# A change to a kernel

A Trainium2 kernel in raw Bass. Each change is traced through the code before it is run; then its result is given, and at the end why.

## The inputs

From the reference program:

~~~python
kernel_name = 'mk_decoder_postln_d1_seqx_r4_19af16'
~~~

The reference program's inputs, by name, type and shape:

~~~text
x: float32 [32, 128, 256]
ctx_2048: float32 [32, 128, 512]
mask_BxS2_fk1: float32 [32, 128]
L0_attn_Wq: float32 [256, 256]
L0_attn_Wk: float32 [256, 256]
L0_attn_Wv: float32 [256, 256]
L0_attn_conv_q: float32 [256, 4]
L0_attn_conv_k: float32 [256, 4]
L0_attn_conv_v: float32 [256, 4]
L0_attn_Wb: float32 [256, 4]
L0_attn_fir_s: float32 [256, 3]
L0_attn_fir_m: float32 [256, 15]
L0_attn_fir_l: float32 [256, 64]
L0_attn_gW1: float32 [5376, 512]
L0_attn_gb1: float32 [512]
L0_attn_gW2: float32 [512, 20]
L0_attn_gb2: float32 [20]
L0_attn_log_tau: float32 [4]
L0_attn_eps_logit: float32 [4, 5]
L0_attn_norm_w: float32 [64]
L0_attn_Wo: float32 [256, 256]
L0_xattn_W_src: float32 [512, 512]
L0_xattn_b_src: float32 [512]
L0_xattn_W_tgt: float32 [256, 256]
L0_xattn_b_tgt: float32 [256]
L0_xattn_W_out: float32 [256, 512]
L0_xattn_b_out: float32 [256]
L0_ffn_w_router: float32 [8, 256]
L0_ffn_wg: float32 [8, 256, 352]
L0_ffn_wu: float32 [8, 256, 352]
L0_ffn_wd: float32 [8, 352, 256]
L0_ffn_wg_s: float32 [256, 352]
L0_ffn_wu_s: float32 [256, 352]
L0_ffn_wd_s: float32 [352, 256]
~~~

## The kernel

This version passes the check below. Parts that the changes do not touch are left out, as marked.

~~~python
import math
import concourse.bass as bass
from concourse import mybir
from contextlib import ExitStack, contextmanager
B, L, D = 32, 128, 256
H, DV = 4, 64
NP = 5
TAPS = 4
FIRS = (3, 15, 64)
CTX = 512
XH, XD = 8, 32
GH = 512
NE, EH = 8, 352
KD = D // 128
BLK = 512
BB = BLK // L
NBLK = B * L // BLK
CB = 32
NC = L // CB
# ... lines 20 to 24 left out
HT = -(-EH // 128)
HR = [min(128, EH - 128 * t) for t in range(HT)]
# ... lines 27 to 32 left out
HK = DV // FC
# ... lines 34 to 60 left out
def staged_pair_loop(eng, count, *stages):
    most = max(lag for _, lag in stages)
    fill = most + most % 2 + 2
    def turn(n):
        for step, lag in stages:
            if 0 <= n - lag < count:
                step((n - lag) // 2, (n - lag) % 2)
    for n in range(fill):
        turn(n)
    with eng.Fori(fill // 2, count // 2) as j:
        for u in range(2):
            for step, lag in stages:
                step(j + (u - lag) // 2, (u - lag) % 2)
    for n in range(count, count + most):
        turn(n)
def overlapped_pairs(eng, count, *steps):
    pairs = count // 2
    first = min(lag for _, _, lag in steps)
    last = max(lag for _, _, lag in steps)
    def turn(j):
        for step, u, lag in steps:
            if 0 <= j - lag < pairs:
# ... lines 83 to 85 left out
    with eng.Fori(last + 1, pairs + first) as j:
        for step, u, lag in steps:
            step(j - lag, u)
    for j in range(pairs + first, pairs + last):
# ... lines 90 to 92 left out
def is_early(j, u, count):
    return isinstance(j, int) and 2 * j + u < count
# ... lines 95 to 97 left out
    def signal(name):
        taken.append(nc.alloc_semaphore(name))
        return taken[-1]
# ... lines 101 to 117 left out
def build_constants(nc, M):
    with signals(nc) as signal, ExitStack() as ctx:
# ... lines 120 to 129 left out
        def _(sp):
# ... lines 131 to 133 left out
            sp.dma_start(norm_w[0:DV, :], M.norm_w_dram).then_inc(loaded, 16)
            sp.dma_start(norm_w[DV:128, :], M.norm_w_dram).then_inc(loaded, 16)
# ... lines 136 to 180 left out
def project(nc, M):
# ... lines 182 to 184 left out
    with signals(nc) as signal, ExitStack() as ctx:
        def sb(name, shape):
            return ctx.enter_context(nc.sbuf_tensor(name, shape, fp32))
# ... lines 188 to 201 left out
        GPART = DV // NBLK
        gsum = sb("gate_rows", [80, GPART, GH])
        gpart = sb("gate_part", [80, 2, GPART, GH])
        psum = ctx.enter_context(nc.psum_tensor("proj_psum", [128, 8, BLK], fp32))
# ... lines 206 to 233 left out
        def _(sp):
# ... lines 235 to 239 left out
            def load_x(j, u):
# ... lines 241 to 247 left out
            pair_loop(sp, NBLK, load_x)
        @block.tensor
        def _(pe):
# ... lines 251 to 259 left out
            def derived(j, u):
# ... lines 261 to 264 left out
                for q in range(BB):
                    tok = slice(q * L, q * L + L)
# ... lines 267 to 274 left out
                for g in range(BB // 2):
                    pe.wait_ge(v_kept, 2 * n + g)
                    for q in (2 * g, 2 * g + 1):
                        for t in range(KD):
                            at = (q % 2) * D + t * 128
                            mm = pe.transpose(psum[:, V_BANK, at:at + 128],
# ... lines 281 to 283 left out
                    for q in (2 * g, 2 * g + 1):
                        for h in range(H):
                            rows = slice((h % 2) * DV, (h % 2) * DV + DV)
                            at = (2 * (q % 2) + h // 2) * L
                            kT = qkv[rows, u, KD + h // 2, q * L:q * L + L]
                            mm = pe.matmul(psum[:, G_BANK + h % 2, at:at + L], kT, kT, start=True, stop=True)
# ... lines 290 to 294 left out
        def _(act):
# ... lines 296 to 329 left out
            def store_qk(j, u):
                act.wait_ge(silu_done, NT * (2 * j + u) + 2 * KD)
                for i, dst in enumerate((M.qT_dram, M.kT_dram)):
                    act.dma_start(dst[:, bass.ds((2 * j + u) * BLK, BLK)].rearrange("(k p) n -> p k n", p=128),
                                  qkv[:, u, KD * i:KD * i + KD, :]).then_inc(qk_stored[u], 16)
            def store_decays(j, u):
                n = 2 * j + u
                act.wait_ge(nd_done, BB * (n + 1))
                for c in range(NC):
                    rows = slice(c * CB, c * CB + CB)
                    act.dma_start(M.nd_dram[bass.ds(BB * n, BB), :, rows, :].rearrange("b h t c -> t (b h) c"),
                                  ndG[rows, u, :, :, rows].rearrange("t b h c -> t (b h) c")).then_inc(nd_stored[u], 16)
                act.dma_start(M.ndg_dram[bass.ds(BB * n, BB)].rearrange("b t n -> t b n"),
                              ndG[:, u, :, :, :].rearrange("t b h c -> t b (h c)")).then_inc(nd_stored[u], 16)
            staged_pair_loop(act, NBLK, (convolved, 0), (store_qk, 0), (small, 1), (store_decays, 2))
            for u in range(2):
                act.wait_ge(qk_stored[u], 32 * (NBLK // 2))
                act.wait_ge(nd_stored[u], 16 * (NC + 1) * (NBLK // 2))
        @block.vector
        def _(dve):
            dve.memset(headsel[:, :], 0.0).then_inc(taps_step, 1)
            dve.wait_ge(taps_step, 1)
            dve.memset(headsel[0:DV, 0:1], 1.0)
            dve.memset(headsel[DV:128, 1:2], 1.0).then_inc(sel_set, 1)
# ... lines 354 to 372 left out
            def decays(j, u):
# ... lines 374 to 395 left out
                dve.wait_ge(nd_stored[u], 16 * (NC + 1) * j)
# ... lines 397 to 437 left out
def invert_and_filter(nc, M):
    NFIR = len(FIRS)
    with signals(nc) as signal, ExitStack() as ctx:
        def sb(name, shape):
            return ctx.enter_context(nc.sbuf_tensor(name, shape, fp32))
        def sem(name):
            return signal(name)
        nd = sb("neg_decay_blocks", [128, NC, CB, CB])
        inv = sb("inverses", [128, NC, CB, CB])
        prod = sb("products", [128, 2, 2, (CB - 1) * (CB - 1)])
        toep = sb("toep", [REACH, 2, NFIR, QUART, TC])
        window = sb("window", [REACH, 2, NQ, B, FC])
        psum = ctx.enter_context(nc.psum_tensor("fir_psum", [128, 2, FC, NQ * B], fp32))
# ... lines 451 to 457 left out
        blank = sem("window_blank")
# ... lines 459 to 464 left out
        def _(sp):
            sp.dma_start(nd[:, :, :, :], M.nd_dram.rearrange("b h (c i) j -> (b h) c i j", i=CB)).then_inc(nd_in, 16)
            sp.wait_ge(blank, 2)
# ... lines 468 to 485 left out
                                 M.value[first:last, chunk, :, :].rearrange("p k b c -> p (k b c)")).then_inc(window_in[u], 16)
            load_window(0, 0)
            load(0, 0)
            load_window(0, 1)
            load(0, 1)
            with sp.Fori(1, NFC // 2) as j:
                for u in range(2):
                    load_window(j, u)
                    load(j, u)
            for g in range(2):
                sp.wait_ge(inv_row[g], CB - 1)
            sp.dma_start(M.inv_dram.rearrange("b h (c i) j -> (b h) c i j", i=CB), inv[:, :, :, :]).then_inc(inv_stored, 16)
            sp.wait_ge(inv_stored, 16)
        @block.gpsimd
        def _(pool):
            pool.memset(toep[:, :, :, :, :], 0.0).then_inc(blank, 1)
            pool.memset(window[:, :, :, :, :], 0.0).then_inc(blank, 1)
        @block.tensor
        def _(pe):
            def filters(j, u):
                n = 2 * j + u
                pe.wait_ge(window_in[u], 16 * NQ * (j + 1))
                pe.wait_ge(fir_kept[u], PIECES * j)
                for w in range(2):
                    pe.wait_ge(toep_in[w], 32 * (n + 1))
                    for c in range(TC):
                        mm = pe.matmul(psum[0:NFIR * QUART, u, TC * w + c, :], toep[:, w, :, :, c].rearrange("p f t -> p (f t)"),
                                       window[:, u, :, :, TC * w + c].rearrange("p q b -> p (q b)"), start=True, stop=True)
                    mm.then_inc(half_done[w], 1)
            pair_loop(pe, NFC, filters)
        @block.scalar
        def _(act):
            def keep(j, u):
                n = 2 * j + u
                act.wait_ge(half_done[1], n + 1)
                for q in range(NQ):
                    for f in range(NFIR):
                        act.activation(M.filtered[q * QUART:(q + 1) * QUART, f, bass.ds(n, 1), :, :].rearrange("p k b c -> p (k b) c"),
                                       psum[f * QUART:(f + 1) * QUART, u, :, q * B:(q + 1) * B].rearrange("p c b -> p b c"),
                                       ACT.Copy).then_inc(fir_kept[u], 1)
            pair_loop(act, NFC, keep)
        @block.vector
        def _(dve):
            dve.memset(inv[:, :, :, :], 0.0).then_inc(inv_set, 1)
            dve.wait_ge(inv_set, 1)
            for c in range(NC):
                ins = dve.memset(inv[:, c, :, :].rearrange("p k i -> p (k i)")[:, 0:CB * CB:CB + 1], 1.0)
            ins.then_inc(inv_set, 1)
            dve.wait_ge(inv_set, 2)
            dve.wait_ge(nd_in, 16)
            for i in range(1, CB):
                for g in range(2):
                    blocks = slice(2 * g, 2 * g + 2)
                    if i > 1:
                        dve.wait_ge(inv_row[g], i - 1)
                    p = prod[:, g, :, 0:i * i].rearrange("p c (k j) -> p c k j", j=i)
                    dve.tensor_tensor(p, inv[:, blocks, 0:i, 0:i], wide(nd[:, blocks, i, 0:i], [128, 2, i, i], 2),
                                      ALU.mult).then_inc(inv_mul[g], 1)
                for g in range(2):
                    blocks = slice(2 * g, 2 * g + 2)
                    dve.wait_ge(inv_mul[g], i)
                    p = prod[:, g, :, 0:i * i].rearrange("p c (k j) -> p c k j", j=i)
                    dve.tensor_reduce(inv[:, blocks, 0:i, i], p, AX.X, ALU.add).then_inc(inv_row[g], 1)
def mix_paths(nc, M):
    P, W, PW = 2, DV * H, 2 * DV * H
    PAIRS = B // P
    with signals(nc) as signal, ExitStack() as ctx:
        def sb(name, shape):
            return ctx.enter_context(nc.sbuf_tensor(name, shape, fp32))
        qT = sb("qT_tiles", [128, KD, P * L])
        kT = sb("kT_tiles", [128, KD, P * L])
        xT = sb("xT_tiles", [128, KD, P * L])
# ... lines 558 to 564 stand in the diff
        sq = sb("path_squares", [128, P, NP, D])
        stat = sb("path_stats", [128, 2, P, NP * H, 4])
        statT = sb("path_statsT", [80, P * L])
        hid = sb("gate_hiddenT", [128, GH // 128, P * L])
        lg = sb("gate_logits", [128, P, H, NP])
        ex = sb("gate_exps", [128, P, NP, H])
        hsum = sb("gate_sums", [128, 4, P, H])
        mean_sq = sb("mixed_mean_squares", [128, 2, P * H])
        mix_r = sb("mixed_inverse_norms", [128, P * H])
        own = sb("own_weighted_value", [128, P, D])
        mixed = sb("mixed", [128, P, D])
        mixT = sb("mixedT", [128, KD, P * L])
        y = sb("residual", [128, P, D])
        bn = sb("ln_stats", [128, P, 6])
        mv = sb("ln_mean_var", [128, P, 2])
        ln_r = sb("ln_inverse_std", [128, P])
        ln_s = sb("ln_shift", [128, P])
        gw1x = sb("gate_w1_x", [128, KD, GH])
        carrier = sb("carrier", [128, 1])
        psum = ctx.enter_context(nc.psum_tensor("mix_psum", [128, 8, 512], fp32))
        EVEN, ODD, CROSS, SOLVE, GATE, TAIL = 0, 1, 2, 4, 5, 7
# ... lines 586 to 592 stand in the diff
        cross_mm = signal("cross_mm")
        rows_mm = signal("solution_rows_mm")
        solved_mm = signal("delta_mm")
        masked = signal("scores_masked")
        cross_kept = signal("cross_kept")
        row_kept = signal("solution_rows_kept")
        rhs_made = signal("rhs_made")
        delta_kept = signal("delta_kept")
        delta_squared = signal("delta_squared")
        paths_squared = signal("paths_squared")
        ssq_made = signal("squares_summed")
        norms_made = signal("norms_made")
        statsT_mm = signal("statsT_mm")
        statT_kept = signal("statT_kept")
        hidden_x_mm = signal("hidden_x_mm")
        hidden_mm = signal("hidden_mm")
        gelu_done = signal("gelu_done")
        logits_mm = signal("logits_mm")
        logits_step = signal("logits_step")
        shifted = signal("logits_shifted")
        exps_done = signal("exps_done")
        probs_step = signal("probs_step")
        probs_done = signal("probs_done")
        own_weighted = signal("own_paths_weighted")
        weighted = signal("paths_weighted")
        mix_step = signal("mix_step")
        mix_summed = signal("mix_summed")
        mix_squared = signal("mix_squared")
        norm_step = signal("mix_norm_step")
        mean_made = signal("mix_mean_squares_made")
        mix_power = signal("mix_power_done")
        mix_scaled = signal("mix_scaled")
        mixT_mm = signal("mixT_mm")
        mixT_kept = signal("mixT_kept")
        output_mm = signal("output_mm")
        ln_step = signal("ln_step")
        residual_kept = signal("residual_kept")
        var_made = signal("ln_var_made")
        ln_power = signal("ln_power_done")
        shift_made = signal("ln_shift_made")
        x1_done = signal("x1_done")
        block = ctx.enter_context(nc.Block())
        def pairs(j, u):
            return bass.ds(P * (2 * j + u), P)
        def tile(j, u, t):
            return P * (2 * j + u) + t
        @block.sync
# ... lines 640 to 657 stand in the diff
                sp.dma_start(xT[:, :, :], M.xT_dram[:, cols].rearrange("(k p) n -> p k n", p=128)).then_inc(gate_in, 16)
            def load_x(j, u):
# ... lines 660 to 670 stand in the diff
                        rows = slice((h % 2) * DV, (h % 2) * DV + DV)
                        at = (2 * t + h // 2) * L
                        cols = slice(t * L, t * L + L)
                        mm = pe.matmul(psum[:, EVEN + h % 2, at:at + L], kT[rows, h // 2, cols], qT[rows, h // 2, cols],
                                       start=True, stop=True)
# ... lines 676 to 681 stand in the diff
                for t in range(P):
                    for h in range(H):
                        at = h * (L - CB)
                        mm = pe.matmul(psum[0:L - CB, CROSS + t, at:at + L - CB], nd[:, t, h, 0:L - CB],
                                       inv[:, t, h, CB:L], start=True, stop=True)
                mm.then_inc(cross_mm, 1)
            def solve_rows(c):
                rows = slice(c * CB, c * CB + CB)
# ... lines 690 to 696 stand in the diff
                    pe.wait_ge(row_kept, NC * i + c)
# ... lines 698 to 704 stand in the diff
            def delta_rows(j, u):
                i = 2 * j + u
                pe.wait_ge(row_kept, NC * (i + 1))
                pe.wait_ge(masked, i + 1)
                for t in range(P):
                    for h in range(H):
                        at = t * W + h * DV
                        mm = pe.matmul(psum[:, DELTA, at:at + DV], att[:, t, h, :], xs[:, u, at:at + DV], start=True, stop=True)
                mm.then_inc(solved_mm, 1)
            def statsT(j, u):
                i = 2 * j + u
                pe.wait_ge(norms_made, i + 1)
                for t in range(P):
                    mm = pe.transpose(psum[0:80, STATT, t * L:t * L + L], stat[:, u, t, :, :].rearrange("p a s -> p (a s)"),
                                      M.ident[:, :])
                mm.then_inc(statsT_mm, 1)
            def hidden_x(m):
                def step(j, u):
                    i = 2 * j + u
                    if m == 0:
                        pe.wait_ge(gate_in, 16 * (i + 1))
                    if m == 0 and not is_early(j, u, 1):
                        pe.wait_ge(gelu_done, 2 * i - 1)
                    if m == 2:
                        pe.wait_ge(gelu_done, 2 * i)
                    at = (m % 2) * P * L
                    for k in range(KD):
                        mm = pe.matmul(psum[:, GATE + m // 2, at:at + P * L], gw1x[:, k, m * 128:m * 128 + 128], xT[:, k, :],
                                       start=(m % 2 == 0 and k == 0), stop=False)
                    mm.then_inc(hidden_x_mm, 1)
                return step
            def hidden_stats(g):
                def step(j, u):
                    i = 2 * j + u
                    if g == 0:
                        pe.wait_ge(statT_kept, i + 1)
                    for m in (2 * g, 2 * g + 1):
                        at = (m % 2) * P * L
                        mm = pe.matmul(psum[:, GATE + g, at:at + P * L], M.gw1s[:, m * 128:m * 128 + 128], statT[:, :],
                                       start=False, stop=(m % 2 == 1))
                    mm.then_inc(hidden_mm, 1)
                return step
            def logits(j, u):
                i = 2 * j + u
                pe.wait_ge(gelu_done, 2 * (i + 1))
                for t in range(P):
                    for m in range(GH // 128):
                        mm = pe.matmul(psum[:, LOGITS, t * H * NP:t * H * NP + H * NP], hid[:, m, t * L:t * L + L],
                                       M.gw2[:, m, :], start=(m == 0), stop=(m == GH // 128 - 1))
                mm.then_inc(logits_mm, 1)
            def mixedT(j, u):
                i = 2 * j + u
                pe.wait_ge(mix_scaled, i + 1)
                pe.wait_ge(residual_kept, i)
                for t in range(P):
                    for k in range(KD):
                        at = k * P * L + t * L
                        mm = pe.transpose(psum[:, TAIL, at:at + L], mixed[:, t, k * 128:k * 128 + 128], M.ident[:, :])
                mm.then_inc(mixT_mm, 1)
            def output(j, u):
                i = 2 * j + u
                pe.wait_ge(mixT_kept, i + 1)
                for t in range(P):
                    for k in range(KD):
                        mm = pe.matmul(psum[:, TAIL, t * D:t * D + D], mixT[:, k, t * L:t * L + L], M.wo[:, k, :],
                                       start=(k == 0), stop=(k == KD - 1))
                mm.then_inc(output_mm, 1)
            pe.wait_ge(gw1x_in, 16)
            staged_pair_loop(pe, PAIRS, (hidden_x(2), 2), (output, 4), (statsT, 2), (solve_rows(2), 1), (hidden_x(3), 2),
                             (hidden_stats(0), 2), (hidden_stats(1), 2), (solve_rows(3), 1), (logits, 2), (hidden_x(0), 1),
                             (delta_rows, 1), (solve_rows(0), 0), (hidden_x(1), 1), (cross_blocks, 0), (scores, 0),
                             (mixedT, 3), (solve_rows(1), 0))
        @block.scalar
        def _(act):
            def square_delta(j, u):
                i = 2 * j + u
                act.wait_ge(delta_kept, i + 1)
                act.activation(sq[:, :, 3, :], delta[:, u, :, :], ACT.Square).then_inc(delta_squared, 1)
# ... lines 783 to 792 stand in the diff
            def keep_rows(c):
                rows = slice(c * CB, c * CB + CB)
                def step(j, u):
                    i = 2 * j + u
                    act.wait_ge(rows_mm, NC * i + c + 1)
                    act.activation(xs[rows, u, :], psum[rows, SOLVE, :], ACT.Copy).then_inc(row_kept, 1)
                return step
            def square_paths(j, u):
                i = 2 * j + u
                act.wait_ge(ssq_made, i)
                for t in range(P):
                    act.activation(sq[:, t, 0:3, :].rearrange("p f (k c) -> p (f k) c", c=FC),
                                   filtered_tile(M, tile(j, u, t)), ACT.Square)
                act.activation(sq[:, :, 4, :].rearrange("p b (k c) -> p b k c", c=FC),
                               M.value[:, :, pairs(j, u), :].rearrange("p k b c -> p b k c"), ACT.Square).then_inc(paths_squared, 1)
            def norms(j, u):
                i = 2 * j + u
                act.wait_ge(ssq_made, i + 1)
                act.activation(stat[:, u, :, :, 3], stat[:, u, :, :, 1], ACT.Sqrt).then_inc(norms_made, 1)
            def copy_stats(j, u):
                i = 2 * j + u
                act.wait_ge(statsT_mm, i + 1)
                act.wait_ge(hidden_mm, 2 * i)
                act.activation(statT[:, :], psum[0:80, STATT, 0:P * L], ACT.Copy).then_inc(statT_kept, 1)
            def gelu(g):
                def step(j, u):
                    i = 2 * j + u
                    act.wait_ge(hidden_mm, 2 * i + g + 1)
                    act.wait_ge(logits_mm, i)
                    for m in (2 * g, 2 * g + 1):
                        at = (m % 2) * P * L
                        a = act.activation(hid[:, m, :], psum[:, GATE + g, at:at + P * L], ACT.Gelu, bias=M.gb1[:, m:m + 1])
                    a.then_inc(gelu_done, 1)
                return step
            def exps(j, u):
                i = 2 * j + u
                act.wait_ge(shifted, i + 1)
                act.wait_ge(weighted, i)
                act.activation(ex[:, :, :, :].rearrange("p b f h -> p b h f"), lg[:, :, :, :], ACT.Exp).then_inc(exps_done, 1)
            def square_mix(j, u):
                i = 2 * j + u
                act.wait_ge(mix_summed, i + 1)
                act.wait_ge(x1_done, i)
                act.activation(y[:, :, :], mixed[:, :, :], ACT.Square).then_inc(mix_squared, 1)
            def copy_mixed(j, u):
                i = 2 * j + u
                act.wait_ge(mixT_mm, i + 1)
                act.wait_ge(output_mm, i)
                act.activation(mixT[:, :, :].rearrange("p k t -> p (k t)"), psum[:, TAIL, :], ACT.Copy).then_inc(mixT_kept, 1)
            def normalize(j, u):
                i = 2 * j + u
                act.wait_ge(shift_made, i + 1)
                for t in range(P):
                    a = act.activation(value_tile(M, tile(j, u, t)), chunks(y[:, t, :]), ACT.Identity, scale=ln_r[:, t:t + 1],
                                       bias=ln_s[:, t:t + 1])
                a.then_inc(x1_done, 1)
            act.wait_ge(blank, 2)
            staged_pair_loop(act, PAIRS, (normalize, 5), (square_mix, 4), (exps, 3), (square_paths, 2), (square_delta, 2),
                             (keep_rows(0), 1), (keep_cross, 1), (copy_mixed, 4), (norms, 2), (keep_rows(1), 1),
                             (copy_stats, 2), (keep_rows(2), 1), (gelu(0), 2), (gelu(1), 2), (keep_rows(3), 1))
        @block.vector
        def _(dve):
            def heads(ap):
                return ap.rearrange("p (h d) -> p h d", d=DV)
            def mask_scores(j, u):
                i = 2 * j + u
                dve.wait_ge(scores_mm, i + 1)
                dve.wait_ge(solved_mm, i)
                dve.tensor_tensor(att[:, :, :, :].rearrange("p u (a b) t -> p b (u a) t", b=2),
                                  psum[:, EVEN:ODD + 1, :].rearrange("p b (a t) -> p b a t", t=L),
                                  wide(wide(M.causal[:, :], [128, 2 * P, L], 1), [128, 2, 2 * P, L], 1),
                                  ALU.mult).then_inc(masked, 1)
            def scale_delta(j, u):
                i = 2 * j + u
                dve.wait_ge(solved_mm, i + 1)
                if not is_early(j, u, 2):
                    dve.wait_ge(mix_summed, i - 1)
                dve.tensor_tensor(heads(delta[:, u, :, :].rearrange("p b w -> p (b w)")), heads(psum[:, DELTA, :]),
                                  wide(M.rq[:, pairs(j, u), :].rearrange("p b h -> p (b h)"), [128, P * H, DV], 2),
                                  ALU.mult).then_inc(delta_kept, 1)
            def path_sums(t):
                def step(j, u):
                    i = 2 * j + u
                    if not is_early(j, u, 2):
# ... lines 877 to 882 left out
            def delta_sums(j, u):
                i = 2 * j + u
                dve.wait_ge(delta_kept, i + 1)
                for s, mag in ((0, False), (2, True)):
                    dve.tensor_reduce(stat[:, u, :, 12:16, s], delta[:, u, :, :].rearrange("p b (h d) -> p b h d", d=DV),
                                      AX.X, ALU.add, apply_absolute_value=mag)
            def square_sums(j, u):
# ... lines 890 to 892 left out
                dve.tensor_reduce(stat[:, u, :, :, 1], sq[:, :, :, :].rearrange("p b f (h d) -> p b (f h) d", d=DV),
# ... lines 894 to 902 left out
                                  wide(wide(M.inv_tau[:, :], [128, H, NP], 2), [128, P, H, NP], 1),
                                  ALU.mult).then_inc(logits_step, 1)
                dve.wait_ge(logits_step, 3 * i + 2)
                dve.tensor_reduce(hsum[:, 0, :, :], lg[:, :, :, :], AX.X, ALU.max).then_inc(logits_step, 1)
                dve.wait_ge(logits_step, 3 * i + 3)
                dve.tensor_tensor(lg[:, :, :, :], lg[:, :, :, :], wide(hsum[:, 0, :, :], [128, P, H, NP], 3),
                                  ALU.subtract).then_inc(shifted, 1)
            def probabilities(j, u):
                i = 2 * j + u
                dve.wait_ge(exps_done, i + 1)
                dve.tensor_reduce(hsum[:, 1, :, :], ex[:, :, :, :].rearrange("p b f h -> p b h f"), AX.X, ALU.add).then_inc(probs_step, 1)
                dve.wait_ge(probs_step, 4 * i + 1)
                dve.reciprocal(hsum[:, 2, :, :], hsum[:, 1, :, :]).then_inc(probs_step, 1)
                dve.wait_ge(probs_step, 4 * i + 2)
                dve.tensor_tensor(hsum[:, 3, :, :], hsum[:, 2, :, :], wide(M.keep[:, :], [128, P, H], 1),
                                  ALU.mult).then_inc(probs_step, 1)
                dve.wait_ge(probs_step, 4 * i + 3)
                dve.tensor_tensor(ex[:, :, :, :], ex[:, :, :, :], wide(hsum[:, 3, :, :], [128, P, NP, H], 2),
                                  ALU.mult).then_inc(probs_step, 1)
                dve.wait_ge(probs_step, 4 * i + 4)
                dve.tensor_tensor(ex[:, :, :, :], ex[:, :, :, :],
                                  wide(M.floor[:, :, :].rearrange("p h f -> p f h"), [128, P, NP, H], 1),
                                  ALU.add).then_inc(probs_done, 1)
            def sum_paths(j, u):
                i = 2 * j + u
                dve.wait_ge(weighted, i + 1)
                dve.wait_ge(mixT_mm, i)
                for t in range(P):
                    ins = dve.tensor_reduce(chunks(mixed[:, t, :]),
                                            M.filtered[:, :, :, bass.ds(tile(j, u, t), 1), :].rearrange("p f k b c -> p k (b c) f"),
                                            AX.X, ALU.add)
                ins.then_inc(mix_step, 1)
                dve.wait_ge(mix_step, i + 1)
                dve.tensor_tensor(mixed[:, :, :], mixed[:, :, :], delta[:, u, :, :], ALU.add).then_inc(mix_summed, 1)
            def mix_norm(j, u):
                i = 2 * j + u
                dve.wait_ge(mix_squared, i + 1)
                dve.tensor_reduce(mean_sq[:, 0, :], heads(y[:, :, :].rearrange("p b w -> p (b w)")), AX.X,
                                  ALU.add).then_inc(norm_step, 1)
                dve.wait_ge(norm_step, i + 1)
                dve.tensor_scalar(mean_sq[:, 1, :], mean_sq[:, 0, :], 1.0 / DV, 1e-5, ALU.mult, ALU.add).then_inc(mean_made, 1)
            def scale_mix(j, u):
                i = 2 * j + u
                dve.wait_ge(mix_power, i + 1)
                own = heads(mixed[:, :, :].rearrange("p b w -> p (b w)"))
                dve.tensor_tensor(own, own, wide(mix_r[:, :], [128, P * H, DV], 2), ALU.mult).then_inc(mix_scaled, 1)
            def residual(j, u):
                i = 2 * j + u
                dve.wait_ge(output_mm, i + 1)
                dve.wait_ge(x_in, 16 * (i + 1))
                dve.tensor_tensor(y[:, :, :].rearrange("p b w -> p (b w)"), psum[:, TAIL, :],
                                  x[:, :, :].rearrange("p b w -> p (b w)"), ALU.add).then_inc(residual_kept, 1)
                dve.wait_ge(residual_kept, i + 1)
                for t in range(P):
                    ins = dve.bn_stats(bn[:, t, :], y[:, t, :])
                ins.then_inc(ln_step, 1)
                dve.wait_ge(ln_step, 2 * i + 1)
                dve.memset(carrier[:, :], 0.0)
                for t in range(P):
                    ins = dve.bn_aggr(mv[:, t, :], bn[:, t, :])
                ins.then_inc(ln_step, 1)
                dve.wait_ge(ln_step, 2 * i + 2)
                dve.tensor_scalar(mv[:, :, 1], mv[:, :, 1], 1e-5, None, ALU.add).then_inc(var_made, 1)
            def ln_shift(j, u):
                i = 2 * j + u
                dve.wait_ge(ln_power, i + 1)
                dve.wait_ge(x1_done, i)
                dve.scalar_tensor_tensor(out=ln_s[:, :], in0=mv[:, :, 0], scalar=-1.0, in1=ln_r[:, :], op0=ALU.mult,
                                         op1=ALU.mult).then_inc(shift_made, 1)
            staged_pair_loop(dve, PAIRS, (probabilities, 3), (scale_delta, 2), (scale_mix, 4), (delta_sums, 2),
                             (square_sums, 2), (path_sums(0), 1), (residual, 4), (mask_scores, 1), (ln_shift, 4),
# ... lines 974 to 980 stand in the diff
                if not is_early(j, u, 2):
                    pool.wait_ge(solved_mm, i - 1)
                for t in range(P):
                    n = tile(j, u, t)
                    ins = pool.tensor_tensor(xs[:, u, t * W:t * W + W].rearrange("p (h k c) -> p h k c", k=HK, c=FC), value_heads(M, n),
                                             over_chunks(M.beta_r[:, bass.ds(n, 1), :].rearrange("p b h -> p (b h)"), H),
                                             ALU.mult)
                ins.then_inc(rhs_made, 1)
            def weight(j, u):
                i = 2 * j + u
                pool.wait_ge(probs_done, i + 1)
                for t in range(P):
                    n = tile(j, u, t)
                    def prob(f0, nf):
                        return over_chunks(ex[:, t, f0:f0 + nf, :].rearrange("p f h -> p (f h)"), nf * H)
                    def split(ap):
                        return ap.rearrange("p (h k c) -> p h k c", k=HK, c=FC)
                    for out, paths, f0, nf in ((split(delta[:, u, t, :]), split(delta[:, u, t, :]), 3, 1),
                                               (split(own[:, t, :]), value_heads(M, n), 4, 1),
                                               (filtered_heads(M, n), filtered_heads(M, n), 0, 3)):
                        ins = pool.tensor_tensor(out, paths, prob(f0, nf), ALU.mult)
                ins.then_inc(own_weighted, 1)
                pool.wait_ge(own_weighted, i + 1)
                pool.tensor_tensor(delta[:, u, :, :], delta[:, u, :, :], own[:, :, :], ALU.add).then_inc(weighted, 1)
            def mix_inverse(j, u):
                i = 2 * j + u
                pool.wait_ge(mean_made, i + 1)
                pool.wait_ge(mix_scaled, i)
                pool.tensor_tensor(mix_r[:, :], mean_sq[:, 1, :], M.minus_half[:, 0:1].broadcast_to([128, P * H]),
                                   ALU.pow).then_inc(mix_power, 1)
            def ln_inverse(j, u):
                i = 2 * j + u
                pool.wait_ge(var_made, i + 1)
                pool.wait_ge(x1_done, i)
                pool.tensor_tensor(ln_r[:, :], mv[:, :, 1], M.minus_half[:, 0:1].broadcast_to([128, P]), ALU.pow
                                   ).then_inc(ln_power, 1)
            staged_pair_loop(pool, PAIRS, (make_rhs, 0), (weight, 3), (ln_inverse, 4), (mix_inverse, 3))
def attend(nc, M):
    SCALE = 1.0 / math.sqrt(XD)
    NK = CTX // 128
    with signals(nc) as signal, ExitStack() as ctx:
        def sb(name, shape):
            return ctx.enter_context(nc.sbuf_tensor(name, shape, fp32))
        def pair(name):
            return [signal(f"{name}{u}") for u in range(2)]
        w_src = sb("w_src", [128, NK, 2 * D])
        w_tgt = sb("w_tgt", [128, KD, D])
        w_out = sb("w_out", [128, 2 * KD, D])
        w_router = sb("w_router", [128, KD, NE])
        b_key = sb("b_key", [128, KD])
        b_tgt = sb("b_tgt", [128, KD])
        b_val = sb("b_val", [128, D])
        b_out = sb("b_out", [128, D])
        cT = sb("ctxT_tile", [128, 2, NK, L])
        mrow = sb("mask_row", [128, 2, L])
        mcol = sb("mask_col", [128, 2, 1])
        shut = sb("mask_shut", [128, 2, L])
        x1 = sb("x1_tile", [128, 2, D])
        x1b = sb("x1_plus_bias", [128, 2, D])
        x1T = sb("x1T_tile", [128, 2, KD, L])
        keyT = sb("keyT", [128, 2, KD, L])
        qryT = sb("queryT", [128, 2, KD, L])
        vraw = sb("value_raw", [128, 2, D])
        val = sb("value_ones", [128, 2, XH, XD + 1])
        sc = sb("scores", [128, 2, XH, L])
        scT = sb("scoresT", [128, 2, XH, L])
        mx = sb("score_max", [128, 2, XH])
        den = sb("softmax_den", [128, 2, XH])
        upd = sb("update", [128, 2, D])
        updT = sb("updateT", [128, 2, KD, L])
        y = sb("residual2", [128, 2, D])
# ... lines 1052 to 1058 left out
        psum = ctx.enter_context(nc.psum_tensor("attend_psum", [128, 2, 2, 512], fp32))
# ... lines 1060 to 1072 left out
        scores_mm = pair("scores_mm")
# ... lines 1074 to 1122 left out
        def _(pe):
# ... lines 1124 to 1151 left out
            def scores(j, u):
                pe.wait_ge(queries_kept[u], j + 1)
                pe.wait_ge(scores_ev[1 - u], j + u)
                for h in range(XH):
                    rows = slice((h % 4) * XD, (h % 4) * XD + XD)
                    at = (h // 4) * 2 * L
                    mm = pe.matmul(spsum[:, h % 4, at:at + L], qryT[rows, u, h // 4, :],
                                   keyT[rows, u, h // 4, :], start=True, stop=True)
                mm.then_inc(scores_mm[u], 1)
# ... lines 1161 to 1264 left out
        def _(dve):
# ... lines 1266 to 1271 left out
            def keep_keys(j, u):
                dve.wait_ge(front_mm[u], NF * j + 1)
                dve.wait_ge(scores_mm[u], j)
# ... lines 1275 to 1292 left out
            def scale_scores(j, u):
                dve.wait_ge(scores_mm[u], j + 1)
# ... lines 1295 to 1355 left out
class SharedExpert:
    GATE, UP, DOWN = 0, 1, 4
    def __init__(self, nc, M, signal, ctx, name, first):
        def sb(what, shape):
            return ctx.enter_context(nc.sbuf_tensor(f"{name}_{what}", shape, fp32))
        self.M, self.first = M, first
# ... lines 1362 to 1364 left out
        self.psum = ctx.enter_context(nc.psum_tensor(f"{name}_psum", [128, 6, BLK], fp32))
# ... lines 1366 to 1371 left out
    def load(self, sp, i):
        if i >= 2:
            sp.wait_ge(self.chunk_mm, HT * (i - 1))
        at = (self.first + i) * BLK
        sp.dma_start(self.x2T[:, i % 2, :, :], self.M.x2T_dram[:, at:at + BLK].rearrange("(k p) n -> p k n", p=128)
                     ).then_inc(self.x2T_in[i % 2], 16)
    def chunk(self, pe, i, t):
        c, rows = HT * i + t, slice(0, HR[t])
# ... lines 1380 to 1383 left out
        for bank, w in ((self.GATE, self.M.wg), (self.UP, self.M.wu)):
            for k in range(KD):
                mm = pe.matmul(self.psum[rows, 2 * (c % 2) + bank, :], w[:, NE, k, t * 128:t * 128 + HR[t]],
                               self.x2T[:, i % 2, k, :], start=(k == 0), stop=(k == KD - 1))
        mm.then_inc(self.chunk_mm, 1)
    def silu(self, act, i, t):
        c, rows = HT * i + t, slice(0, HR[t])
# ... lines 1391 to 1393 left out
        act.activation(self.gate[rows, c % 2, :], self.psum[rows, 2 * (c % 2) + self.GATE, :], ACT.Silu
                       ).then_inc(self.silu_done, 1)
    def hidden(self, dve, i, t):
        c, rows = HT * i + t, slice(0, HR[t])
# ... lines 1398 to 1400 left out
        dve.tensor_tensor(self.hidT[rows, i % 2, t, :], self.psum[rows, 2 * (c % 2) + self.UP, :],
                          self.gate[rows, c % 2, :], ALU.mult).then_inc(self.hid_done, 1)
    def down(self, pe, i):
        pe.wait_ge(self.hid_done, HT * (i + 1))
        for g in range(2):
            if i >= 1:
                pe.wait_ge(self.base_done, 2 * i + g - 1)
            for q in (2 * g, 2 * g + 1):
                at = (q % 2) * D
                for t in range(HT):
                    mm = pe.matmul(self.psum[:, self.DOWN + g, at:at + D], self.hidT[0:HR[t], i % 2, t, q * L:q * L + L],
# ... lines 1412 to 1420 left out
        def sb(name, shape, dt=fp32):
            return ctx.enter_context(nc.sbuf_tensor(name, shape, dt))
        share = SharedExpert(nc, M, signal, ctx, "early", 0)
        ones = sb("ones", [128, 128])
        before = sb("before", [128, 128])
# ... lines 1426 to 1599 left out
def experts(nc, M):
    with signals(nc) as signal, ExitStack() as ctx:
        def sb(name, shape):
            return ctx.enter_context(nc.sbuf_tensor(name, shape, fp32))
        def pair(name):
            return [signal(f"{name}{u}") for u in range(2)]
        rows = sb("unit_rows", [128, 2, D])
# ... lines 1607 to 1611 left out
        psum = ctx.enter_context(nc.psum_tensor("unit_psum", [128, 2, 4, 512], fp32))
        TURN, GATE, UP, DOWN = range(4)
# ... lines 1614 to 1626 left out
        def _(sp):
            def load(j, u):
                sp.wait_ge(turned[u], j)
                sp.dma_start(rows[:, u, :], M.rows_dram[bass.ds((2 * j + u) * L, L), :]).then_inc(rows_in[u], 16)
            pair_loop(sp, SLOT_TILES, load)
        @block.tensor
        def _(pe):
# ... lines 1634 to 1638 left out
            def turn_rows(j, u):
                pe.wait_ge(rows_in[u], 16 * (j + 1))
                pe.wait_ge(hidT_done[u], j)
                for k in range(KD):
                    mm = pe.transpose(psum[:, u, TURN, k * L:k * L + L], rows[:, u, k * 128:k * 128 + 128], M.ident[:, :])
# ... lines 1644 to 1667 left out
            staged_pair_loop(pe, SLOT_TILES, (choose("down"), 3), (choose("gate_up"), 1), (down, 3), (turn_hidden, 2),
                             (gate_up, 1), (turn_rows, 0))
        @block.scalar
        def _(act):
# ... lines 1672 to 1690 left out
            staged_pair_loop(act, SLOT_TILES, (copy_hidden, 2), (silu, 1), (copy_rows, 0), (store, 3))
# ... lines 1692 to 1694 left out
        def _(dve):
# ... lines 1696 to 1703 left out
            staged_pair_loop(dve, SLOT_TILES, (multiply, 1), (copy_out, 2))
def combine(nc, M, out):
    NBUF = 8
    G = 4
    LATE = SHARED - EARLY
    with signals(nc) as signal, ExitStack() as ctx:
        def sb(name, shape):
            return ctx.enter_context(nc.sbuf_tensor(name, shape, fp32))
# ... lines 1712 to 1737 left out
        def _(pool):
            def power(q):
                cols = slice(G * q, G * q + G)
                pool.wait_ge(var_done, q + 1)
                pool.tensor_tensor(rstd[:, cols], var[:, cols], M.minus_half[:, 0:1].broadcast_to([128, G]), ALU.pow
# ... lines 1743 to 1771 left out
        def _(dve):
# ... lines 1773 to 1787 left out
            def ask_power(q):
                cols = slice(G * q, G * q + G)
                dve.tensor_scalar(var[:, cols], mv[:, cols, 1], 1e-5, None, ALU.add).then_inc(var_done, 1)
            def shifts(q):
                cols = slice(G * q, G * q + G)
                dve.wait_ge(rstd_done, q + 1)
                dve.scalar_tensor_tensor(out=shift[:, cols], in0=mv[:, cols, 0], scalar=-1.0, in1=rstd[:, cols],
# ... lines 1795 to 1823 left out
        def sb(name, shape, dt=fp32):
            return ctx.enter_context(nc.sbuf_tensor(name, shape, dt))
        M.value = sb("value", [128, NFC, B, FC])
        M.ident = sb("ident", [128, 128])
        M.minus_half = sb("minus_half", [128, 1])
# ... lines 1829 to 1851 left out
        M.logits = sb("router_logits", [128, B, NE])
        M.weight = sb("expert_weight", [128, B, 2])
        M.place = sb("row_of_token", [128, 2, B], mybir.dt.uint32)
        M.expert_of = sb("expert_of_unit", [128, SLOT_TILES], mybir.dt.uint32)
        M.x2 = sb("x2", [128, B, D])
        M.wg = sb("wg", [128, NE + 1, KD, EH])
        M.wu = sb("wu", [128, NE + 1, KD, EH])
        M.wd = sb("wd", [128, NE + 1, HT, D])
        attend(nc, M)
        M.base = M.value[:, :, :, :].rearrange("p k b c -> p (k b c)").rearrange("p (b d) -> p b d", d=D)
# ... lines 1862 to 1864 left out
def kernel(**inputs):
# ... lines 1866 to 1879 left out
    stat_scale = np.array([[1 / DV], [1 / DV], [1 / DV], [1.0]] * (H * NP), np.float32)
    arrays = dict(
# ... lines 1882 to 1884 left out
        fir=fir, gw1=f["attn_gW1"], gw1s=f["attn_gW1"][D:].reshape(H * NP * 4, DV, GH),
        gb1=f["attn_gb1"].reshape(GH // 128, 128).T, gw2=f["attn_gW2"], gb2=f["attn_gb2"],
        log_tau=f["attn_log_tau"], eps_logit=f["attn_eps_logit"],
        norm_w=f["attn_norm_w"].reshape(DV, 1), wo=f["attn_Wo"], stat_scale=stat_scale,
# ... lines 1889 to 1894 left out
    M = Memory()
# ... lines 1896 to 1901 left out
    M.x_dram, M.xT_dram, M.ctxT_dram, M.mask_dram = ap["x"], ap["xT"], ap["ctxT"], ap["mask"]
    M.mask_col_dram, M.b_key_dram = ap["mask_col"], ap["b_key"]
    M.wq_dram, M.wk_dram, M.wv_dram, M.wb_dram = ap["wq"], ap["wk"], ap["wv"], ap["wb"]
    M.conv_q_dram, M.conv_k_dram, M.conv_v_dram = ap["conv_q"], ap["conv_k"], ap["conv_v"]
    M.fir_dram, M.gw1_dram, M.gw1s_dram, M.gb1_dram = ap["fir"], ap["gw1"], ap["gw1s"], ap["gb1"]
    M.gw2_dram, M.gb2_dram, M.log_tau, M.eps_logit = ap["gw2"], ap["gb2"], ap["log_tau"], ap["eps_logit"]
    M.norm_w_dram, M.wo_dram, M.stat_scale_dram = ap["norm_w"], ap["wo"], ap["stat_scale"]
    M.w_srcT_dram, M.b_src_dram, M.w_tgtT_dram, M.b_tgt_dram = ap["w_srcT"], ap["b_src"], ap["w_tgtT"], ap["b_tgt"]
    M.w_outT_dram, M.b_out_dram, M.w_routerT_dram = ap["w_outT"], ap["b_out"], ap["w_routerT"]
    M.wg_dram, M.wu_dram, M.wd_dram = ap["wg"], ap["wu"], ap["wd"]
    M.wg_s_dram, M.wu_s_dram, M.wd_s_dram = ap["wg_s"], ap["wu_s"], ap["wd_s"]
    M.qT_dram = nc.dram_tensor("qT", [D, tokens], fp32).ap()
    M.kT_dram = nc.dram_tensor("kT", [D, tokens], fp32).ap()
    M.nd_dram = nc.dram_tensor("nd", [B, H, L, CB], fp32).ap()
    M.ndg_dram = nc.dram_tensor("ndg", [B, L, H * L], fp32).ap()
    M.inv_dram = nc.dram_tensor("inv", [B, H, L, CB], fp32).ap()
    M.x2T_dram = nc.dram_tensor("x2T", [D, tokens], fp32).ap()
    M.rows_dram = nc.dram_tensor("rows", [SLOT_TILES * L, D], fp32).ap()
    M.outs_dram = nc.dram_tensor("outs", [SLOT_TILES * L, D], fp32).ap()
# ... lines 1921 to 1924 left out
~~~

## The check

Each version is built for the chip and then run in the instruction-level simulator with its race detector on. The run must end, and the outputs must be finite and agree with the reference within bounds. A version can fail by a data race, a semaphore race, a deadlock, NaN or inf, wrong values, a read of memory that it has not written, or a refusal by the build. The simulator fills memory that was never written with NaN and refuses most reads of bytes that still belong to an earlier tile.

## Change 1, to the kernel above

~~~diff
--- before.py
+++ after.py
@@ -558,7 +558,7 @@
         x = sb("x_tiles", [128, P, D])
         nd = sb("neg_decay_gram", [128, P, H, L])
         inv = sb("inv_tiles", [128, P, H, L])
-        solver = sb("solver_blocks", [128, P, H, L])
+        solver = sb("solver_blocks", [128, 2, P, H, L])
         att = sb("causal_scores", [128, P, H, L])
         xs = sb("beta_r_v_to_solution", [128, 2, PW])
         delta = sb("delta_path", [128, 2, P, W])
@@ -586,7 +586,9 @@
         DELTA, STATT, LOGITS = EVEN, CROSS, CROSS + 1
         gw1x_in = signal("gate_w1_x_in")
         blank = signal("inverses_blank")
-        solve_in = signal("solve_tiles_in")
+        keys_in = signal("qk_tiles_in")
+        grams_in = signal("gram_tiles_in")
+        solver_in = [signal(f"solver_blocks_in{u}") for u in range(2)]
         gate_in = signal("gate_tiles_in")
         x_in = signal("x_tiles_in")
         scores_mm = signal("scores_mm")
@@ -640,18 +642,29 @@
         def _(sp):
             sp.dma_start(gw1x[:, :, :], M.gw1_dram[0:D, :].rearrange("(k p) n -> p k n", p=128)).then_inc(gw1x_in, 16)
             sp.wait_ge(blank, 2)
-            def load_solve(j, u):
+            def load_keys(j, u):
                 cols = bass.ds(P * L * (2 * j + u), P * L)
-                sp.wait_ge(rows_mm, NC * (2 * j + u))
-                sp.dma_start(kT[:, :, :], M.kT_dram[:, cols].rearrange("(k p) n -> p k n", p=128)).then_inc(solve_in, 16)
-                sp.dma_start(qT[:, :, :], M.qT_dram[:, cols].rearrange("(k p) n -> p k n", p=128)).then_inc(solve_in, 16)
+                sp.wait_ge(scores_mm, 2 * j + u)
+                sp.dma_start(kT[:, :, :], M.kT_dram[:, cols].rearrange("(k p) n -> p k n", p=128)).then_inc(keys_in, 16)
+                sp.dma_start(qT[:, :, :], M.qT_dram[:, cols].rearrange("(k p) n -> p k n", p=128)).then_inc(keys_in, 16)
+            def inverse_rows(j, u, c):
+                rows = slice(c * CB, c * CB + CB)
+                return M.inv_dram[pairs(j, u), :, rows, :].rearrange("b h t c -> t (b h) c")
+            def load_grams(j, u):
+                sp.wait_ge(cross_mm, 2 * j + u)
                 sp.dma_start(nd[:, :, :, :].rearrange("p b h c -> p b (h c)"),
-                             M.ndg_dram[pairs(j, u)].rearrange("b t n -> t b n")).then_inc(solve_in, 16)
+                             M.ndg_dram[pairs(j, u)].rearrange("b t n -> t b n")).then_inc(grams_in, 16)
                 for c in range(NC):
                     rows = slice(c * CB, c * CB + CB)
-                    for blocks in (inv, solver):
-                        sp.dma_start(blocks[rows, :, :, rows].rearrange("t b h c -> t (b h) c"),
-                                     M.inv_dram[pairs(j, u), :, rows, :].rearrange("b h t c -> t (b h) c")).then_inc(solve_in, 16)
+                    sp.dma_start(inv[rows, :, :, rows].rearrange("t b h c -> t (b h) c"),
+                                 inverse_rows(j, u, c)).then_inc(grams_in, 16)
+            def load_solver(j, u):
+                if not is_early(j, u, 2):
+                    sp.wait_ge(rows_mm, NC * (2 * j + u - 1))
+                for c in range(NC):
+                    rows = slice(c * CB, c * CB + CB)
+                    sp.dma_start(solver[rows, u, :, :, rows].rearrange("t b h c -> t (b h) c"),
+                                 inverse_rows(j, u, c)).then_inc(solver_in[u], 16)
             def load_gate(j, u):
                 cols = bass.ds(P * L * (2 * j + u), P * L)
                 sp.wait_ge(hidden_x_mm, GH // 128 * (2 * j + u))
@@ -660,11 +673,12 @@
                 cols = bass.ds(P * L * (2 * j + u), P * L)
                 sp.wait_ge(residual_kept, 2 * j + u)
                 sp.dma_start(x[:, :, :], M.x_dram[cols, :].rearrange("(b t) n -> t b n", t=L)).then_inc(x_in, 16)
-            staged_pair_loop(sp, PAIRS, (load_gate, 1), (load_solve, 0), (load_x, 3))
+            staged_pair_loop(sp, PAIRS, (load_gate, 1), (load_solver, 0), (load_keys, 0), (load_grams, 0), (load_x, 3))
         @block.tensor
         def _(pe):
             def scores(j, u):
                 i = 2 * j + u
+                pe.wait_ge(keys_in, 2 * 16 * (i + 1))
                 pe.wait_ge(delta_kept, i)
                 for t in range(P):
                     for h in range(H):
@@ -676,6 +690,7 @@
                 mm.then_inc(scores_mm, 1)
             def cross_blocks(j, u):
                 i = 2 * j + u
+                pe.wait_ge(grams_in, (1 + NC) * 16 * (i + 1))
                 if not is_early(j, u, 2):
                     pe.wait_ge(statT_kept, i - 1)
                     pe.wait_ge(shifted, i - 1)
@@ -690,7 +705,7 @@
                 def step(j, u):
                     i = 2 * j + u
                     if c == 0:
-                        pe.wait_ge(solve_in, (3 + 2 * NC) * 16 * (i + 1))
+                        pe.wait_ge(solver_in[u], NC * 16 * (j + 1))
                         pe.wait_ge(rhs_made, i + 1)
                     if c == 1:
                         pe.wait_ge(cross_kept, i + 1)
@@ -698,7 +713,7 @@
                     for t in range(P):
                         for h in range(H):
                             at = t * W + h * DV
-                            mm = pe.matmul(psum[rows, SOLVE, at:at + DV], solver[:, t, h, rows], xs[:, u, at:at + DV],
+                            mm = pe.matmul(psum[rows, SOLVE, at:at + DV], solver[:, u, t, h, rows], xs[:, u, at:at + DV],
                                            start=True, stop=True)
                     mm.then_inc(rows_mm, 1)
                 return step
@@ -783,10 +798,11 @@
             def keep_cross(j, u):
                 i = 2 * j + u
                 act.wait_ge(cross_mm, i + 1)
-                act.wait_ge(rows_mm, NC * i)
+                if not is_early(j, u, 2):
+                    act.wait_ge(rows_mm, NC * (i - 1))
                 for c in range(1, NC):
                     rows = slice(0, c * CB)
-                    a = act.activation(solver[rows, :, :, c * CB:c * CB + CB],
+                    a = act.activation(solver[rows, u, :, :, c * CB:c * CB + CB],
                                        psum[rows, CROSS:CROSS + P, 0:H * (L - CB)].rearrange("p b (h c) -> p b h c", h=H)[:, :, :, (c - 1) * CB:c * CB],
                                        ACT.Copy)
                 a.then_inc(cross_kept, 1)
@@ -974,7 +990,7 @@
                              (sum_paths, 3), (path_sums(1), 0), (shift_logits, 2), (mix_norm, 3))
         @block.gpsimd
         def _(pool):
-            pool.memset(solver[:, :, :, :], 0.0).then_inc(blank, 1)
+            pool.memset(solver[:, :, :, :, :], 0.0).then_inc(blank, 1)
             pool.memset(inv[:, :, :, :], 0.0).then_inc(blank, 1)
             def make_rhs(j, u):
                 i = 2 * j + u
~~~

### Trace

1. The hunks, in order.
 - `solver` goes from `[128, P, H, L]` to `[128, 2, P, H, L]`.
 - `solve_in` becomes `keys_in`, `grams_in` and the pair `solver_in[u]`.
 - `load_solve` becomes `load_keys` (kT, qT), `load_grams` (nd, inv) and `load_solver`, and the SP stage list changes with it.
 - `scores` gains a wait on `keys_in`, and `cross_blocks` one on `grams_in`.
 - `solve_rows(0)` waits on `solver_in[u]`, and the matmul reads `solver[:, u, t, h, rows]`.
 - `keep_cross` weakens its `rows_mm` wait and writes half `u`.
 - The GpSimd memset covers five dimensions.

2. Space. Per partition `solver` was 2·4·128·4 = 4096 bytes and is now 8192. The printed tiles of `mix_paths` come to about 65 KiB: sq 10, solver 8, nd, inv, att, xs, delta, hid and gw1x 4 each, the rest about 19. `M.value` is 32 KiB. Three filtered paths of the same size, as the indexing suggests, add 96 KiB. Constants such as gw1s and wo take a few KiB more. That makes roughly 200 of the 208 KiB that the Trainium skill's SBUF page calls usable. Some persistent allocations are left out, so the exact total cannot be formed. The printed lines show no overflow.

3. Shapes. `solver[rows, u, :, :, rows]` has an integer at dim 1, which leaves `[32, 2, 4, 32]` and fits "t b h c". The strides of b (512) and h (128) merge to 8 steps. `inverse_rows` gives 32 × 8 × 32 from DRAM, as before. The matmul's stationary slice is `[128, 32]`, with the partitions still dim 0. In `staged_pair_loop` the passed `u` is `(u - lag) % 2`, a Python integer, so it indexes both the list and the tile. `pairs` is defined before the sync block. These forms are legal.

4. First contents. The memset writes both solver halves. SP passes `sp.wait_ge(blank, 2)` before any load into `solver`, and ACT has `act.wait_ge(blank, 2)`. `solve_rows(c)` reads all 128 partitions of columns 32c to 32c+31. The diagonal block comes from the DMA, partitions above it from `keep_cross`, and partitions below it are the zeros. Column block 0 needs only the DMA and zeros. Block 1 onwards has `pe.wait_ge(cross_kept, i + 1)` at c = 1. No unwritten byte is read.

5. Can `load_solver` overwrite a half still in use? Pairs 0 and 1 go to fresh halves without a wait. Pair 2 waits for `rows_mm` 4·1 = 4, which is all four row steps of pair 0. Pair 7 waits for 24, pairs 0 to 5 finished, so its former tenant, pair 5, is done. Pair 15 waits for 56, covering pair 13. Matmuls complete in program order per the Trainium skill's TensorE page, so the count names those reads. The reuse is ordered.

6. Can increments of two loads meet one wait? `solver_in[0]` receives 4·16 = 64 per pair. Pair 0's reader waits for 64, pair 2's for 128. The load of pair 2 starts only after pair 0's rows, whose first step waited for the full 64. For pair 15, j = 7 and the value is 512. `keys_in` gives 32 per pair: load 1 waits for `scores_mm` 1, and `scores` for pair 0 waited for 32. `grams_in` gives (1+4)·16 = 80 per pair: load 1 waits for `cross_mm` 1, behind a wait for 80. The last values are 512 and 1280. The Trainium skill's DMA page warns of two in-flight DMAs filling one count. Here every wait is for the full sum, and the next group cannot start earlier, so the warning is met.

7. WAR on single tiles. kT and qT are read only in `scores`; `sp.wait_ge(scores_mm, 2 * j + u)` releases them. nd and inv are read only in `cross_blocks`; `cross_mm` releases them. `solve_rows(0)` no longer guards these reads, but each reader now has its own wait.

8. Does the weaker ACT wait expose solver? `keep_cross` for pair 2 writes half 0 after `rows_mm` 4, so pair 0's reads are over. By that wait alone PE may still read pair 1, in half 1. Moreover ACT runs `keep_rows(0)` first, which waited for `rows_mm` 4i+1. PE issues `solve_rows(0)` of pair i after `solve_rows(3)` of pair i−1, so that count already implies the old 4i. DMA and ACT writes for the same pair touch disjoint blocks: the diagonal against partitions below 32c in those columns.

9. PSUM. CROSS is shared with STATT, and CROSS+1 with LOGITS. `cross_blocks` keeps its waits on `statT_kept` and `shifted`. The read by `keep_cross` of pair i closes before PE passes `solve_rows(1)` of pair i, through `cross_kept`. The next `statsT` and `cross_blocks` come after that in PE order. `scores` keeps `delta_kept`, so DELTA in the EVEN bank is safe. No bank overlap opens.

10. Deadlock. At SP turn n the order is gate n−1, solver n, keys n, grams n, x n−3. Gate n−1 needs `hidden_x` of pair n−2, which PE issues early in turn n ahead of any need for gate n−1. Solver n needs rows of n−2, finished in PE turn n−1. Keys and grams n need PE turn n−1. `load_x` for n−3 needs the residual of n−4. That depends on `output` of n−4 early in PE turn n, and the loads for turn n were already issued. Turn 0 has only unguarded or zero waits. At turn 15 the same order holds, and the drain turns hold only gate and x. No cycle appears.

11. Early guards. SP's largest lag is 3, so fill is 6; ACT's is 5, so fill is 8. Both peel pairs 0 and 1, and `is_early(j, u, 2)` applies to exactly those. No wait goes negative. Three more semaphores for this phase stay within the 256 on the core, of which some are reserved.

12. Forecast. The riskiest new access is the DMA and ACT write of pair i into half u while row solves run. `rows_mm` at NC·(i−1) closes it. The split loads have complete per-group counts, and their readers all wait. What remains is the unformed SBUF total. The version should pass.

Verdict before the run: it passes the check (chance of passing: 93 in 100).

### Result

The version passed the check. It also gave the right result on a Trainium2 chip.

## Why change 1 passed

A near version failed with a semaphore race:

~~~text
SemaphoreRace: SP (I-2587) increments semaphore 104:solver_blocks_in from 64 to 80 and is not ordered after PE (I-2818)'s wait for it >= 64, which can be met by SP (I-2572) (incremented it to 16), SP (I-2573) (incremented it to 32), SP (I-2574) (incremented it to 48), SP (I-2575) (incremented it to 64) and also by SP (I-2573) (incremented it to 32), SP (I-2574) (incremented it to 48), SP (I-2575) (incremented it to 64) and this update: on hardware the wait may pass after either.
~~~

From that version to this one:

~~~diff
--- before.py
+++ after.py
@@ -589,5 +589,5 @@
         keys_in = signal("qk_tiles_in")
         grams_in = signal("gram_tiles_in")
-        solver_in = signal("solver_blocks_in")
+        solver_in = [signal(f"solver_blocks_in{u}") for u in range(2)]
         gate_in = signal("gate_tiles_in")
         x_in = signal("x_tiles_in")
@@ -665,5 +665,5 @@
                     rows = slice(c * CB, c * CB + CB)
                     sp.dma_start(solver[rows, u, :, :, rows].rearrange("t b h c -> t (b h) c"),
-                                 inverse_rows(j, u, c)).then_inc(solver_in, 16)
+                                 inverse_rows(j, u, c)).then_inc(solver_in[u], 16)
             def load_gate(j, u):
                 cols = bass.ds(P * L * (2 * j + u), P * L)
@@ -706,5 +706,5 @@
                     i = 2 * j + u
                     if c == 0:
-                        pe.wait_ge(solver_in, NC * 16 * (i + 1))
+                        pe.wait_ge(solver_in[u], NC * 16 * (j + 1))
                         pe.wait_ge(rhs_made, i + 1)
                     if c == 1:
~~~

The risky place is `load_solver`. Its guard sits under `if not is_early(j, u, 2)`, so pairs 0 and 1 load with no `rows_mm` wait, and both loads can be in flight together. That is safe only because each half counts on its own semaphore: `.then_inc(solver_in[u], 16)` and `pe.wait_ge(solver_in[u], NC * 16 * (j + 1))`. Pair 0 brings `solver_in[0]` to 64. Pair 2, the next on it, first waits for `rows_mm` 4, behind PE's wait for 64.

The near version used one `solver_in` for both halves and waited for `NC * 16 * (i + 1)`. The message shows four increments reaching 64 and I-2587 taking it from 64 to 80, unordered with PE's wait for 64. I-2587 is likely pair 1's first load. That wait can be met without I-2572, so PE could read a diagonal block that has not landed.

The rule is in the message and in the Trainium skill's DMA page: two DMAs in flight on one semaphore can fill each other's count, so where a reader waits for less than the full sum of what can be in flight, one cure is a semaphore of its own for each in-flight slot. The page reports stale data from this on trn2; the near version on a chip is not run.

`keys_in` and `grams_in` may stay single, since `scores_mm` and `cross_mm` hold each next load behind the previous full wait. Overwriting a half is closed by `sp.wait_ge(rows_mm, NC * (2 * j + u - 1))`.

The trace in hindsight. The forecast was right. Step 6 decided it: it asked whether two loads can meet one wait, and closed it with 64 per pair on each `solver_in[u]`, pair 2 held behind pair 0's rows. Recounted, its last values hold: 512, 512 and 1280. It did not spell out that loads 0 and 1 overlap, but step 5 states that both go without a wait. Step 5's thresholds 4, 24 and 56 also hold, as do step 11's fills of 6 and 8. Step 2 rested on left-out allocations and an inferred filtered size; the build settles that the tiles fit. The run agrees with step 10 that no cycle forms.

To carry over. When a load is double-buffered and its first two trips lose their wait, check that no reader's threshold can be reached by the other half's DMA increments; a count per half, with reuse gated behind the earlier full wait, keeps it sound.
